# A change to a kernel

A Trainium2 kernel in Tile. Each change is traced through the code before it is run; then its result is given, and at the end why.

## The inputs

From the reference program:

~~~python
kernel_name = 'mk_seq_preln_d1_jaxref_r2_fc97ed'
_drawn_inputs = setup_inputs
def setup_inputs(seed: int=0):
    np.random.seed(seed)
    _w = jnp.asarray
    def _L0_attn_setup():
        import jax, jax.numpy as jnp
        import numpy as np
        EPS = 1e-08
        def unit_projection(x):
            f = jnp.fft.fft(x)
            f = f / (jnp.abs(f) + EPS)
            return jnp.fft.ifft(f).real
        def bind(a, b):
            return jnp.fft.ifft(jnp.fft.fft(a) * jnp.fft.fft(b)).real
        def unbind(s, a):
            return jnp.fft.ifft(jnp.fft.fft(s) * jnp.conj(jnp.fft.fft(a))).real
        key = jax.random.key(seed)
        B, S, D = (4, 2048, 512)
        ks = jax.random.split(key, 7)
        scale = 1.0 / np.sqrt(D)
        x = jax.random.normal(ks[0], (B, S, D), dtype=jnp.float32)
        Wq = jax.random.uniform(ks[1], (D, D), jnp.float32, -scale, scale)
        bq = jax.random.uniform(ks[2], (D,), jnp.float32, -scale, scale)
        Wk = jax.random.uniform(ks[3], (D, D), jnp.float32, -scale, scale)
        bk = jax.random.uniform(ks[4], (D,), jnp.float32, -scale, scale)
        Wv = jax.random.uniform(ks[5], (D, D), jnp.float32, -scale, scale)
        bv = jax.random.uniform(ks[6], (D,), jnp.float32, -scale, scale)
        return {'x': x, 'Wq': Wq, 'bq': bq, 'Wk': Wk, 'bk': bk, 'Wv': Wv, 'bv': bv}
    _L0_attn_in = _L0_attn_setup()
    def _L0_ffn_setup():
        import jax, jax.numpy as jnp
        import numpy as np
        DIM = 512
        DEPTH = 7
        PAR = 8
        N_NODES = 2 ** (DEPTH + 1) - 1
        WIDTH = PAR * N_NODES
        key = jax.random.key(seed)
        k1, k2, k3, k4 = jax.random.split(key, 4)
        init_k = float(np.sqrt(1.0 / DIM))
        init_k2 = float(np.sqrt(1.0 / ((DEPTH + 1) * PAR)))
        oldx = jax.random.normal(k1, (4, 1024, DIM), dtype=jnp.float32)
        W_in = jax.random.uniform(k2, (WIDTH, DIM), jnp.float32, -init_k, init_k)
        b_in = jax.random.uniform(k3, (WIDTH,), jnp.float32, -init_k, init_k)
        W_out = jax.random.uniform(k4, (DIM, WIDTH), jnp.float32, -init_k2, init_k2)
        return {'oldx': oldx, 'W_in': W_in, 'b_in': b_in, 'W_out': W_out}
    _L0_ffn_in = _L0_ffn_setup()
    _d = {'L0_attn_x': _L0_attn_in['x'], 'L0_attn_Wq': _L0_attn_in['Wq'], 'L0_attn_bq': _L0_attn_in['bq'], 'L0_attn_Wk': _L0_attn_in['Wk'], 'L0_attn_bk': _L0_attn_in['bk'], 'L0_attn_Wv': _L0_attn_in['Wv'], 'L0_attn_bv': _L0_attn_in['bv'], 'L0_ffn_W_in': _L0_ffn_in['W_in'], 'L0_ffn_b_in': _L0_ffn_in['b_in'], 'L0_ffn_W_out': _L0_ffn_in['W_out']}
    _x0 = _d['L0_attn_x']
    _d['L0_attn_x'] = jax.random.normal(jax.random.fold_in(jax.random.key(seed), 1), (2, 4096, 512), dtype=_x0.dtype)
    del _x0
    return _d
def setup_inputs(seed=0):
    import zlib
    import numpy as np
    out = dict(_drawn_inputs(seed))
    spreads = {}
    factors = {'L0_ffn_b_in': 5.354}
    for name, (base, spread) in spreads.items():
        noise = np.random.default_rng([zlib.crc32(name.encode()), seed]).standard_normal(out[name].shape)
        drawn = base * np.exp(spread * noise) if base else spread * noise
        out[name] = jnp.asarray(drawn.astype(out[name].dtype))
    for name, factor in factors.items():
        out[name] = (out[name] * factor).astype(out[name].dtype)
    return out
~~~

## The kernel

This version passes the check below.

~~~python
import math
from contextlib import ExitStack
import numpy as np
import concourse.bass as bass
import concourse.tile as tile
from concourse import mybir
from concourse._compat import with_exitstack
F32 = mybir.dt.float32
F16 = mybir.dt.float16
BF16 = mybir.dt.bfloat16
I32 = mybir.dt.int32
AF = mybir.ActivationFunctionType
ALU = mybir.AluOpType
P = 128
D = 512
NB, SEQ = 2, 4096
C = 256
TT = C // P
NCH = NB * SEQ // C
CPB = SEQ // C
NT = 8
NINT, NLEAF = 127, 128
SX = 2.0 ** 10
SW = 2.0 ** 10
ISL = 1.0 / (SX * SW)
SA = 2.0 ** 6
ISO = 1.0 / (SA * SW)
SO = 2.0 ** 3
SG = 2.0 ** 18
ISY = 1.0 / (SO * SG)
BIG = 2.0 ** 14
EPS_U = 1e-8
EPS_LN = 1e-5
NGAT, NPQ, NPL = 7, 2, 2
KEYS = dict(T=46.0, load=-60, ln1=-46, qkv=0, nyq=12, freq=8, freqq=16, freqo=20, idft=30, ffn=46, ffno=52, ffn_d=3,
            ffne=64, leaf=75, leaf_d=10)
def _split16(a):
    hi = a.astype(np.float16)
    lo = (a - hi.astype(np.float64)).astype(np.float16)
    return hi, lo
def _constants():
    n = np.arange(D)
    f = np.arange(D // 2)
    ang = 2 * np.pi * ((np.outer(n, f)) % D) / D
    ft = np.zeros((D, D))
    ft[:, :256] = np.cos(ang)
    ft[:, 256:] = -np.sin(ang)
    ft[:, 256] = (-1.0) ** n
    g = np.zeros((D, D))
    w = np.full(256, 2.0 / D)
    w[0] = 1.0 / D
    g[:256] = w[:, None] * np.cos(ang.T)
    g[256:] = -w[:, None] * np.sin(ang.T)
    g[256] = 0.0
    ghi, glo = _split16(g * SG)
    alt = np.zeros((4, TT, D))
    for t in range(TT):
        alt[2 * t:2 * t + 2, t] = (-1.0) ** n * SG / D
    def anc(level, pos):
        out = []
        for d in range(level):
            a = pos >> (level - d)
            out.append((2 ** d - 1 + a, (pos >> (level - d - 1)) & 1))
        return out
    mi = np.zeros((P, P))
    for level in range(7):
        for pos in range(2 ** level):
            m = 2 ** level - 1 + pos
            for a, right in anc(level, pos):
                mi[a, m] = 1.0 if right else -1.0
                mi[127, m] -= 1.0 if right else 0.0
    ml = np.zeros((P, P))
    for pos in range(128):
        for a, right in anc(7, pos):
            ml[a, pos] = 1.0 if right else -1.0
            ml[127, pos] -= 1.0 if right else 0.0
    import ml_dtypes
    bf = ml_dtypes.bfloat16
    rm = np.full((P, 1), ISL)
    rm[0] = 0.0
    return {
        "c_ft": ft.astype(np.float32),
        "c_ghi": ghi, "c_glo": glo,
        "c_alt": alt.astype(np.float16),
        "c_mint": (mi * BIG / ISL).astype(bf),
        "c_mleaf": ml.astype(bf),
        "c_iota": (np.arange(P)[:, None] + P * np.arange(NT)[None, :]).astype(np.float16),
        "c_rowmask": rm.astype(np.float32),
        "c_tri": np.triu(np.ones((P, P))).astype(np.float16),
        "c_one": np.ones((P, P), np.float16),
        "c_id32": np.eye(P, dtype=np.float32),
        "c_ident": np.eye(P).astype(np.float16),
    }
class View:
    def __init__(self, buf, dummy, chain=()):
        self.buf, self.d, self.chain = buf, dummy, chain
    def __getitem__(self, idx):
        return View(self.buf, self.d[idx], self.chain + (("i", idx),))
    def flat(self):
        names = " ".join(f"a{k}" for k in range(self.d.ndim - 1))
        return View(self.buf, np.broadcast_to(np.int8(0), (self.d.shape[0], int(np.prod(self.d.shape[1:])))),
                    self.chain + (("r", f"p {names} -> p ({names})"),))
    def perm(self, pat, order):
        return View(self.buf, self.d.transpose(order), self.chain + (("r", pat),))
    def bc(self, n):
        p, m = self.d.shape
        return View(self.buf, np.broadcast_to(np.int8(0), (p, n, m)), self.chain + (("b", [p, n, m]),))
    @property
    def n(self):
        return int(np.prod(self.d.shape[1:]))
    @property
    def ap(self):
        t = self.buf.real()
        for op, v in self.chain:
            if op == "i":
                t = t[v]
            elif op == "r":
                t = t.rearrange(v)
            else:
                t = t[:, None, :].to_broadcast(v)
        return t
class Buf:
    def __init__(self, pool, shape, dt, tag, name, bufs, psum):
        self.args = (pool, shape, dt, tag, name, bufs)
        self.psum, self.dt = psum, dt
        self.tile = None
        self.writers, self.readers, self.ops = [], [], []
    def real(self):
        if self.tile is None:
            pool, shape, dt, tag, name, bufs = self.args
            self.tile = pool.tile(shape, dt, name=name, tag=tag, bufs=bufs)
        return self.tile
class Op:
    __slots__ = ("eng", "cost", "fns", "key", "deps", "out", "nd", "ready", "end", "lat", "table", "dma", "start", "name", "issue")
LOG_EXP = "natural_log_exp_and_others"
class Plan:
    ENG = ("pe", "act", "dve", "pool", "sp")
    def __init__(self, nc):
        self.nc = nc
        self.ops = []
        self.tags = {}
        self.base = 0.0
        self.grp = None
    def tile(self, pool, shape, dt, tag, name, bufs=1, psum=False):
        b = Buf(pool, shape, dt, tag, name, bufs, psum)
        lst = self.tags.setdefault((id(pool), tag), [])
        lst.append(b)
        return View(b, np.broadcast_to(np.int8(0), shape))
    def at(self, key):
        self.base = key
    def group(self):
        plan = self
        class G:
            def __enter__(self):
                plan.grp = plan._new("pe")
            def __exit__(self, *a):
                plan.grp = None
        return G()
    def _new(self, eng):
        o = Op()
        o.eng, o.cost, o.fns, o.deps, o.out, o.lat, o.table, o.dma, o.name = eng, 0.0, [], set(), [], 0.0, None, 0.0, None
        o.issue = set()
        o.key = self.base + 1e-5 * len(self.ops)
        self.ops.append(o)
        return o
    def rec(self, eng, cost, fn, w, r, table=None, lat=0.06, dma=0.0):
        o = self.grp if self.grp is not None else self._new(eng)
        o.cost += cost
        o.fns.append(fn)
        o.table, o.lat, o.dma = table, lat, dma
        o.name = o.name or (list(w) + list(r))[0].buf.args[4]
        for v in list(w) + list(r):
            b = v.buf
            if b.ops[-1:] != [o]:
                b.ops.append(o)
        for v in r:
            o.deps.update(v.buf.writers)
            v.buf.readers.append(o)
        for v in w:
            b = v.buf
            o.deps.update(b.readers)
            if b.readers:
                b.readers, b.writers = [], []
            if b.psum:
                o.deps.update(b.writers)
            b.writers.append(o)
        o.deps.discard(o)
        return o
    def mm(self, out, lhs, rhs, start, stop, cols=None):
        n = cols or rhs.n
        f = 4 if lhs.buf.dt == F32 else 1
        self.rec("pe", max(0.061, f * (n / 2400 + 0.008)),
                 lambda: self.nc.tensor.matmul(out.ap, lhs.ap, rhs.ap, start=start, stop=stop, skip_group_check=True),
                 [out], [lhs, rhs])
    def act(self, out, src, func, bias=None, scale=None, table=None, accum=None):
        kw, r, w = {}, [src], [out]
        c = 0.132 if src.buf.psum else 0.173
        for k, v in (("bias", bias), ("scale", scale)):
            if isinstance(v, View):
                r.append(v)
                c += 0.09
        if accum is not None:
            w.append(accum)
        def fn():
            kw = {}
            if bias is not None:
                kw["bias"] = bias.ap if isinstance(bias, View) else bias
            if scale is not None:
                kw["scale"] = scale.ap if isinstance(scale, View) else scale
            if accum is not None:
                kw["accum_out"] = accum.ap
            self.nc.scalar.activation(out.ap, src.ap, func, **kw)
        self.rec("act", c + out.n / 1400, fn, w, r, table=table)
    def dve(self, method, out, *args, extra_w=(), fast=False, **kw):
        views = [a for a in args if isinstance(a, View)]
        n = max([out.n] + [v.n for v in views])
        def fn():
            getattr(self.nc.vector, method)(
                out.ap, *[a.ap if isinstance(a, View) else a for a in args],
                **{k: (v.ap if isinstance(v, View) else v) for k, v in kw.items()})
        w = [out] + [v for v in kw.values() if isinstance(v, View)]
        self.rec("dve", 0.063 + n / (1920 if fast else 960), fn, w, views)
    def dma(self, fn, w, r, nbytes):
        self.rec("sp", 0.06, fn, w, r, lat=2.0, dma=nbytes / 360e3)
    def load(self, out, src, nbytes):
        self.dma(lambda: self.nc.sync.dma_start(out.ap, src), [out], [], nbytes)
    def order(self, switch=1.3, penalty=8.0):
        import heapq
        for lst in self.tags.values():
            for k in range(1, len(lst)):
                first = lst[k].ops[0]
                after = lst[k - 1].ops[0]
                if k >= lst[k].args[5]:
                    first.deps.update(lst[k - lst[k].args[5]].ops)
                first.deps.discard(first)
                if after is not first and after not in first.deps:
                    first.issue.add(after)
        for o in self.ops:
            o.nd = len(o.deps) + len(o.issue)
            o.ready = 0.0
            for d in o.deps:
                d.out.append((o, True))
            for d in o.issue:
                d.out.append((o, False))
        pend = {e: [] for e in self.ENG}
        avail = {e: [] for e in self.ENG}
        free = {e: 0.0 for e in self.ENG}
        num = {id(o): k for k, o in enumerate(self.ops)}
        for o in self.ops:
            if o.nd == 0:
                heapq.heappush(pend[o.eng], (0.0, num[id(o)], o))
        table, dma_free, done = None, 0.0, []
        total = len(self.ops)
        while len(done) < total:
            best = None
            for e in self.ENG:
                t = free[e]
                if not avail[e]:
                    if not pend[e]:
                        continue
                    t = max(t, pend[e][0][0])
                if best is None or t < best[0]:
                    best = (t, e)
            t, e = best
            while pend[e] and pend[e][0][0] <= t + 1e-9:
                _, k, o = heapq.heappop(pend[e])
                heapq.heappush(avail[e], (o.key, k, o))
            cost = 0.0
            if e == "act":
                pick = min(avail[e], key=lambda q: (q[0] + (penalty if q[2].table not in (None, table) else 0.0), q[1]))
                avail[e].remove(pick)
                heapq.heapify(avail[e])
                o = pick[2]
                if o.table not in (None, table):
                    table = o.table
                    cost = switch
                    if table == LOG_EXP:
                        o.fns.insert(0, lambda: self.nc.scalar.preload_act_table_set(LOG_EXP))
            else:
                o = heapq.heappop(avail[e])[2]
            o.start = t
            free[e] = t + cost + o.cost
            o.end = free[e] + o.lat
            if o.dma:
                dma_free = max(dma_free, free[e]) + o.dma
                o.end = dma_free + o.lat
            done.append(o)
            for c, data in o.out:
                c.nd -= 1
                c.ready = max(c.ready, o.end if data else o.start + 1e-4)
                if c.nd == 0:
                    heapq.heappush(pend[c.eng], (c.ready, num[id(c)], c))
        self.span = max(o.end for o in done)
        done.sort(key=lambda o: o.start)
        return done
    def emit(self, tc):
        with tc.manual_schedule():
            for o in self.order():
                for fn in o.fns:
                    fn()
@with_exitstack
def body(ctx: ExitStack, tc: tile.TileContext, a, out, NCH=NCH, K=None):
    nc = tc.nc
    p = Plan(nc)
    wp = ctx.enter_context(tc.tile_pool(name="wp", bufs=1))
    sp = ctx.enter_context(tc.tile_pool(name="sp", bufs=1))
    dp = ctx.enter_context(tc.tile_pool(name="dp", bufs=1, space=bass.MemoryType.DRAM))
    pp = ctx.enter_context(tc.tile_pool(name="pp", bufs=1, space=bass.MemoryType.PSUM))
    K = {**KEYS, **(K or {})}
    def W(shape, dt, name):
        return p.tile(wp, shape, dt, name, name)
    def tl(shape, dt, tag, name, bufs=1):
        return p.tile(sp, shape, dt, tag, f"{tag}_{name}", bufs)
    def ps(shape, dt, tag, name, bufs=1):
        return p.tile(pp, shape, dt, tag, f"{tag}_{name}", bufs, psum=True)
    def const(name, shape, dt):
        t = W(shape, dt, name)
        p.load(t, a[name], 2e4)
        return t
    p.at(-1000)
    rowmask = const("c_rowmask", [P, 1], F32)
    small = W([P, 4], F32, "small")
    for k, v in enumerate((EPS_U, EPS_LN, 0.0, math.log(SX))):
        p.dve("memset", small[:, k:k + 1], v)
    eps_u, eps_ln, zero, lnsx = (small[:, k:k + 1] for k in range(4))
    nrow = W([65, C], F32, "nrow")
    p.dve("memset", nrow, 0.0)
    wq_h, wq_l = W([P, 4, 3 * D], F16, "wq_h"), W([P, 4, 3 * D], F16, "wq_l")
    wi_h, wi_l = W([P, 4, NT * P], F16, "wi_h"), W([P, 4, NT * P], F16, "wi_l")
    wo_h, wo_l = W([P, NT, D], F16, "wo_h"), W([P, NT, D], F16, "wo_l")
    g_h, g_l = W([P, 4, D], F16, "g_h"), W([P, 4, D], F16, "g_l")
    table = p.tile(dp, [NT * NLEAF, 2 * D], F32, "table", "table")
    bq, bi = W([P, 12], F32, "bq"), W([P, 16], F32, "bi")
    st = {}
    def fold(src, bias, nm):
        raw = tl([P, 2, D], F32, "gat", nm, NGAT)
        p.load(raw[:, 0], src, P * D * 4)
        u = tl([P, 2], F32, "u", nm, 4)
        p.dve("reduce_sum", u[:, 0:1], raw[:, 0], axis=mybir.AxisListType.X)
        p.dve("tensor_scalar", u[:, 1:2], bias, u[:, 0:1], 1.0 / D, ALU.subtract, ALU.mult)
        return raw, u
    def prologue_qkv():
        ftc = tl([P, 4, D], F32, "big", "ft")
        for m in (1, 2, 0):
            p.at(-900 + 10 * ((m + 2) % 3))
            ws = tl([P, 4, D], F32, ("E1", "x1")[m % 2], f"w{m}", (1, 3)[1 - m % 2]) if 0 else None
            ws = []
            for e in range(4):
                raw, u = fold(a["w_qkv"][m, e * P:(e + 1) * P, :], bq[:, m * 4 + e:m * 4 + e + 1], f"wq{m}{e}")
                p.dve("tensor_scalar", raw[:, 1], raw[:, 0], u[:, 1:2], None, ALU.add, fast=True)
                ws.append(raw[:, 1])
            if m == 1:
                p.load(ftc, a["c_ft"].rearrange("(k p) n -> p k n", p=P), D * D * 4)
            for d in range(4):
                pt = ps([P, D], F32, "pq", f"w{m}{d}", NPQ)
                with p.group():
                    for e in range(4):
                        p.mm(pt, ws[e][:, d * P:(d + 1) * P], ftc[:, e], e == 0, e == 3)
                hi = wq_h[:, d, m * D:(m + 1) * D]
                p.act(hi, pt, AF.Copy, scale=SW)
                p.dve("scalar_tensor_tensor", wq_l[:, d, m * D:(m + 1) * D], pt, SW, hi, ALU.mult, ALU.subtract)
    def prologue_in(m):
        raw, u = fold(a["w_in"][m * P:(m + 1) * P, :], bi[:, m:m + 1], f"wi{m}")
        if m < NT:
            hi = tl([P, D], F16, "n_hi", f"wi{m}", 2)
            lo = tl([P, D], F16, "n_lo", f"wi{m}", 2)
            p.dve("tensor_scalar", raw[:, 1], raw[:, 0], u[:, 1:2], SW, ALU.add, ALU.mult, fast=True)
            p.act(hi, raw[:, 1], AF.Copy)
            p.dve("tensor_tensor", lo, raw[:, 1], hi, ALU.subtract)
            transpose(wi_h[:, :, m * P:(m + 1) * P], hi)
            transpose(wi_l[:, :, m * P:(m + 1) * P], lo)
        else:
            r = m - NT
            p.dve("tensor_scalar", raw[:, 1], raw[:, 0], u[:, 1:2], None, ALU.add, fast=True)
            p.dma(lambda: nc.sync.dma_start(table[r * P:(r + 1) * P, 0:D].ap, raw[:, 1].ap), [table], [raw], P * D * 4)
    def prologue_out(m):
        raw = tl([P, 2, D], F32, "gat", f"wo{m}", NGAT)
        p.load(raw[:, 0], a["w_out"][m * P:(m + 1) * P, :], P * D * 4)
        p.act(wo_h[:, m, :], raw[:, 0], AF.Copy, scale=SW)
        p.dve("scalar_tensor_tensor", wo_l[:, m, :], raw[:, 0], SW, wo_h[:, m, :], ALU.mult, ALU.subtract)
    def transpose(dst, src):
        p.dma(lambda: nc.sync.dma_start_transpose(dst.ap, src.ap), [dst], [src], P * D * 2 * 1.3)
    def norm_coef(i, t, tag, mean, var, scale=1.0):
        rs = tl([P, 2], F32, f"{tag}_rs", f"{i}{t}", 4)
        p.act(rs[:, 0:1], var, AF.Ln, bias=eps_ln, scale=scale, table=LOG_EXP)
        p.act(rs[:, 0:1], rs[:, 0:1], AF.Exp, bias=lnsx, scale=-0.5, table=LOG_EXP)
        p.dve("scalar_tensor_tensor", rs[:, 1:2], mean, -1.0, rs[:, 0:1], ALU.mult, ALU.mult)
        p.dve("tensor_scalar", rs[:, 1:2], rs[:, 1:2], SX, None, ALU.add)
        return rs
    def norm_split(i, t, x, rs, tag, xs_bufs, xh, xl):
        xs = tl([P, D], F32, f"{tag}_xs", f"{i}{t}", xs_bufs)
        p.act(xs, x, AF.Identity, bias=rs[:, 1:2], scale=rs[:, 0:1])
        hi = tl([P, D], F16, "n_hi", f"{tag}{i}{t}", 2)
        lo = tl([P, D], F16, "n_lo", f"{tag}{i}{t}", 2)
        p.act(hi, xs, AF.Copy)
        p.dve("tensor_tensor", lo, xs, hi, ALU.subtract)
        transpose(xh[:, :, t * P:(t + 1) * P], hi)
        transpose(xl[:, :, t * P:(t + 1) * P], lo)
        return xs
    def bn(i, t, x, tag):
        b = tl([P, 8], F32, f"{tag}_bn", f"{i}{t}", 4)
        p.dve("bn_stats", b[:, 0:6], x)
        p.dve("bn_aggr", b[:, 6:8], b[:, 0:6])
        return b[:, 6:7], b[:, 7:8]
    def stage_ln1(i):
        s = st.setdefault(i, {})
        x = tl([P, TT, D], F32, "x", i, 2)
        p.at(i * K["T"] + K["load"])
        p.load(x, a["x"][i * C:(i + 1) * C, :].rearrange("(t p) d -> p t d", p=P), C * D * 4)
        p.at(i * K["T"] + K["ln1"])
        s["x"] = x
        s["xh1"], s["xl1"] = (tl([P, 4, C], F16, g, i, 2) for g in ("n1_th", "n1_tl"))
        for t in range(TT):
            mean, var = bn(i, t, x[:, t], "n1")
            rs = norm_coef(i, t, "n1", mean, var)
            norm_split(i, t, x[:, t], rs, "n1", 2, s["xh1"], s["xl1"])
    def project(pt, wh, wl, col, xh, xl, first):
        n = 0
        with p.group():
            for w, x in ((wh, xh), (wl, xh), (wh, xl)):
                for k in range(4):
                    p.mm(pt, w[:, k, col:col + P], x[:, k, :], first and n == 0, n == 11)
                    n += 1
    def stage_qkv(i):
        s = st[i]
        p.at(i * K["T"] + K["qkv"])
        s["E"] = {}
        for m in (1, 2, 0):
            e = tl([P, 2, 2, C], F32, f"E{m}", i, 1)
            for ri in range(2):
                pt = ps([P, 2, C], F32, "pq", f"{i}_{m}{ri}", NPQ)
                for ft in range(2):
                    project(pt[:, ft], wq_h, wq_l, m * D + ri * 256 + ft * P, s["xh1"], s["xl1"], ft == 0)
                if ri == 0:
                    p.act(e[:, 0], pt, AF.Copy, scale=ISL)
                else:
                    p.act(e[:, 1, 0], pt[:, 0], AF.Copy, scale=rowmask)
                    p.act(e[:, 1, 1], pt[:, 1], AF.Copy, scale=ISL)
                    p.act(nrow[32 * m:32 * m + 1], pt[0:1, 0], AF.Copy, scale=ISL)
            s["E"][m] = e
    def mul(o, x, y):
        p.dve("tensor_tensor", o, x, y, ALU.mult)
    def stage_freq(i):
        s = st[i]
        first = i % CPB == 0
        E = {m: View(e.buf, np.broadcast_to(np.int8(0), (P, 2, 2 * C)), e.chain + (("r", "p r f c -> p r (f c)"),))
             for m, e in s["E"].items()}
        eq, ek, ev = E[0], E[1], E[2]
        p.at(i * K["T"] + K["freq"])
        sq = tl([P, 2, 2, 2 * C], F32, "big", f"sq{i}", 1)
        m2 = tl([P, 2, 2 * C], F32, "m2", i, 1)
        for j, e in ((0, ek), (1, ev)):
            p.act(sq[:, j], e, AF.Square)
        p.dve("tensor_tensor", m2, sq[:, :, 0], sq[:, :, 1], ALU.add)
        ln = lambda v, **kw: p.act(v, v, AF.Ln, table=LOG_EXP, **kw)
        ex = lambda v, **kw: p.act(v, v, AF.Exp, table=LOG_EXP, bias=zero, **kw)
        ln(m2, bias=zero)
        ex(m2, scale=0.5)
        ln(m2, bias=eps_u)
        y = tl([P, 2 * C], F32, "y", i, 1)
        p.dve("tensor_tensor", y, m2[:, 0], m2[:, 1], ALU.add)
        ex(y, scale=-1.0)
        mul(ek, ek, y.bc(2))
        pr = tl([P, 2, 2, 2 * C], F32, "big", f"pr{i}", 1)
        mul(pr[:, 0], ek, ev)
        mul(pr[:, 1, 0], ek[:, 0], ev[:, 1])
        mul(pr[:, 1, 1], ek[:, 1], ev[:, 0])
        sm = tl([P, 2, 2, C], F32, "sm", i, 1)
        for ri in range(2):
            for ft in range(2):
                c0 = slice(ft * C, (ft + 1) * C)
                init = 0.0 if first else st["sc"][:, ri, ft:ft + 1]
                p.dve("tensor_tensor_scan", sm[:, ri, ft], pr[:, ri, 0, c0], pr[:, ri, 1, c0], init,
                      ALU.add, ALU.subtract if ri == 0 else ALU.add)
        sc = tl([P, 2, 2], F32, "sc", i, 2)
        p.dve("tensor_copy", sc, sm[:, :, :, C - 1])
        st["sc"] = sc
        smf = View(sm.buf, np.broadcast_to(np.int8(0), (P, 2, 2 * C)), sm.chain + (("r", "p r f c -> p r (f c)"),))
        p.at(i * K["T"] + K["freqq"])
        sqq = tl([P, 2, 2 * C], F32, "sqq", i, 1)
        mq = tl([P, 2 * C], F32, "mq", i, 1)
        p.act(sqq, eq, AF.Square)
        p.dve("tensor_tensor", mq, sqq[:, 0], sqq[:, 1], ALU.add)
        ln(mq, bias=zero)
        ex(mq, scale=0.5)
        ln(mq, bias=eps_u)
        ex(mq, scale=-1.0)
        p.dve("scalar_tensor_tensor", eq, eq, SO, mq.bc(2), ALU.mult, ALU.mult)
        p.at(i * K["T"] + K["freqo"])
        po = tl([P, 2, 2, 2 * C], F32, "big", f"po{i}", 1)
        mul(po[:, 0], smf, eq)
        mul(po[:, 1, 0], smf[:, 1], eq[:, 0])
        mul(po[:, 1, 1], smf[:, 0], eq[:, 1])
        p.dve("tensor_tensor", sqq[:, 0], po[:, 0, 0], po[:, 0, 1], ALU.add)
        p.dve("tensor_tensor", sqq[:, 1], po[:, 1, 0], po[:, 1, 1], ALU.subtract)
        oh, ol = tl([P, 4, C], F16, "oh", i, 1), tl([P, 4, C], F16, "ol", i, 1)
        p.act(oh.flat(), sqq.flat(), AF.Copy)
        p.dve("tensor_tensor", ol.flat(), sqq.flat(), oh.flat(), ALU.subtract)
        s["oh"], s["ol"] = oh, ol
    def stage_nyq(i):
        s = st[i]
        first = i % CPB == 0
        p.at(i * K["T"] + K["nyq"])
        pt = ps([P, TT, 65], F32, "pm", f"t{i}", 1)
        for t in range(TT):
            p.rec("pe", 0.12, (lambda t: lambda: nc.tensor.transpose(
                pt[:, t].ap, nrow[:, t * P:(t + 1) * P].ap, id32[:65, :65].ap))(t), [pt], [nrow, id32])
        nt = tl([P, 3, TT], F32, "nt", i, 2)
        p.dve("tensor_copy", nt, pt[:, :, 0:65:32].perm("p t x -> p x t", (0, 2, 1)))
        n2 = nt.flat()
        ab = tl([P, 3 * TT], F32, "n_ab", i, 2)
        p.dve("scalar_tensor_tensor", ab, n2, -1.0, n2, ALU.mult, ALU.max)
        p.dve("tensor_scalar", ab, ab, EPS_U, None, ALU.add)
        p.dve("reciprocal", ab, ab)
        un = tl([P, 3, TT], F32, "n_un", i, 2)
        mul(un.flat(), n2, ab)
        pn = tl([P, TT], F32, "n_pn", i, 2)
        mul(pn, un[:, 1], un[:, 2])
        hl = tl([P, 2, TT], F16, "n_hl", i, 2)
        p.dve("tensor_copy", hl[:, 0], pn)
        p.dve("tensor_tensor", hl[:, 1], pn, hl[:, 0], ALU.subtract)
        pm = ps([P, 2, 2, TT], F32, "pm", f"c{i}", 1)
        p.mm(pm[:, 0].flat(), tri, hl.flat(), True, True)
        p.mm(pm[:, 1].flat(), one, hl.flat(), True, True)
        cs = tl([P, 2, 2, TT], F32, "n_cs", i, 2)
        p.dve("tensor_copy", cs, pm)
        c2 = tl([P, 2, TT], F32, "n_c2", i, 2)
        p.dve("tensor_tensor", c2, cs[:, :, 0], cs[:, :, 1], ALU.add)
        carry = zero if first else st["nc"]
        sn = tl([P, TT], F32, "n_sn", i, 2)
        ncar = tl([P, 1], F32, "n_car", i, 2)
        p.dve("tensor_tensor", sn[:, 0:1], c2[:, 0, 0:1], carry, ALU.add)
        p.dve("scalar_tensor_tensor", sn[:, 1:2], c2[:, 0, 1:2], c2[:, 1, 0:1], carry, ALU.add, ALU.add)
        p.dve("scalar_tensor_tensor", ncar, c2[:, 1, 0:1], c2[:, 1, 1:2], carry, ALU.add, ALU.add)
        st["nc"] = ncar
        p.dve("scalar_tensor_tensor", sn, sn, SO, un[:, 0], ALU.mult, ALU.mult)
        oh = tl([P, TT, 2], F16, "n_oh", i, 2)
        p.dve("tensor_copy", oh[:, :, 0], sn)
        p.dve("tensor_tensor", oh[:, :, 1], sn, oh[:, :, 0], ALU.subtract)
        pr = ps([P, P], F32, "pm", f"r{i}", 1)
        p.mm(pr[:4], oh.flat(), ident, True, True)
        nr = tl([4, P], F16, "n_nr", i, 2)
        p.act(nr, pr[:4], AF.Copy)
        s["nr"] = nr
    def stage_idft(i):
        s = st[i]
        x1 = tl([P, TT, D], F32, "x1", i, 3)
        s["x1"] = x1
        s["xs"] = []
        s["xh2"], s["xl2"] = (tl([P, 4, C], F16, g, i, 2) for g in ("n2_th", "n2_tl"))
        for t in range(TT):
            p.at(i * K["T"] + K["idft"])
            py = ps([P, D], F32, "po", f"y{i}_{t}", 2)
            c0 = slice(t * P, (t + 1) * P)
            n = 0
            with p.group():
                for k in range(4):
                    for o, g in ((s["oh"], g_h), (s["oh"], g_l), (s["ol"], g_h)):
                        p.mm(py, o[:, k, c0], g[:, k, :], n == 0, False)
                        n += 1
                p.mm(py, s["nr"], alt[:, t], False, True)
            p.dve("scalar_tensor_tensor", x1[:, t], py, ISY, s["x"][:, t], ALU.mult, ALU.add)
            mean, var = bn(i, t, x1[:, t], "n2")
            rs = norm_coef(i, t, "n2", mean, var)
            s["xs"].append(norm_split(i, t, x1[:, t], rs, "n2", 4, s["xh2"], s["xl2"]))
    def stage_ffn(i):
        s = st[i]
        po = [ps([P, D], F32, "po", f"f{i}_{t}", 2) for t in range(TT)]
        s["idx"] = []
        npr = NT // 2
        for pr in range(npr):
            p.at(i * K["T"] + K["ffn"] + pr * K["ffn_d"])
            pl = ps([P, 2, C], F32, "pl", f"{i}_{pr}", NPL)
            for j in range(2):
                project(pl[:, j], wi_h, wi_l, (2 * pr + j) * P, s["xh2"], s["xl2"], j == 0)
            dec = tl([P, 2, C], BF16, "dec", f"{i}_{pr}", 2)
            p.dve("tensor_scalar", dec.flat(), pl.flat(), 0.0, None, ALU.is_gt)
            p.mm(pl.flat(), mint, dec.flat(), False, True)
            a32 = tl([P, 2, C], F32, "a32", f"{i}_{pr}", 2)
            p.act(a32, pl, AF.Silu, scale=ISL, table="silu")
            ah, al = tl([P, 2, C], F16, "ah", f"{i}_{pr}", 4), tl([P, 2, C], F16, "al", f"{i}_{pr}", 4)
            p.act(ah, a32, AF.Copy, scale=SA)
            p.dve("scalar_tensor_tensor", al, a32, SA, ah, ALU.mult, ALU.subtract)
            pv = ps([P, 2, C], F32, "pv", f"{i}_{pr}", 1)
            p.mm(pv.flat(), mleaf, dec.flat(), True, True)
            oneh = tl([P, 2, C], F16, "oneh", f"{i}_{pr}", 1)
            p.act(oneh, pv, AF.Relu, bias=1.0)
            pi = ps([P, 2, TT], F32, "pm", f"i{i}_{pr}", 1)
            with p.group():
                for j in range(2):
                    for t in range(TT):
                        p.mm(pi[:, j, t:t + 1], oneh[:, j, t * P:(t + 1) * P],
                             iota[:, 2 * pr + j:2 * pr + j + 1], True, True)
            idx = tl([P, 2, TT], I32, "idx", f"{i}_{pr}", 8)
            p.dve("tensor_copy", idx, pi)
            s["idx"].append(idx)
            p.at(i * K["T"] + K["ffno"] + pr * K["ffn_d"])
            for t in range(TT):
                with p.group():
                    for j in range(2):
                        for n, (o, w) in enumerate(((ah, wo_h), (ah, wo_l), (al, wo_h))):
                            p.mm(po[t], o[:, j, t * P:(t + 1) * P], w[:, 2 * pr + j, :],
                                 pr == 0 and j == 0 and n == 0, pr == npr - 1 and j == 1 and n == 2)
        p.at(i * K["T"] + K["ffne"])
        for t in range(TT):
            p.dve("scalar_tensor_tensor", s["x1"][:, t], po[t], ISO, s["x1"][:, t], ALU.mult, ALU.add)
    def stage_leaf(i):
        s = st[i]
        y0 = s["x1"]
        q = 0
        for h in range(0, NT, 4):
            for t in range(TT):
                p.at(i * K["T"] + K["leaf"] + q * K["leaf_d"])
                q += 1
                dot = tl([P, 8], F32, "dot", f"{i}{t}{h}", 3)
                gs = []
                for r in range(h, h + 4):
                    g = tl([P, 2 * D], F32, "gat", f"{i}_{t}{r}", NGAT)
                    idx = s["idx"][r // 2]
                    def gather(g=g, idx=idx, r=r, t=t):
                        nc.gpsimd.indirect_dma_start(
                            out=g.ap, out_offset=None, in_=table.ap,
                            in_offset=bass.IndirectOffsetOnAxis(ap=idx[:, r % 2, t:t + 1].ap, axis=0),
                            bounds_check=NT * NLEAF - 1)
                    p.rec("pool", 1.04, gather, [g], [idx, table], lat=2.0, dma=P * 2 * D * 4 / 360e3)
                    gs.append(g)
                    dump = tl([P, D], BF16, "dump", f"{i}_{t}{r}", 1)
                    p.dve("tensor_tensor_reduce", dump, g[:, 0:D], s["xs"][t], 1.0 / SX, 0.0, ALU.mult, ALU.add,
                          accum_out=dot[:, r - h:r - h + 1])
                p.act(dot[:, 4:8], dot[:, 0:4], AF.Silu, table="silu")
                for r in range(4):
                    p.dve("scalar_tensor_tensor", y0[:, t], gs[r][:, D:], dot[:, 4 + r:5 + r], y0[:, t],
                          ALU.mult, ALU.add)
        p.dma(lambda: nc.sync.dma_start(out[i * C:(i + 1) * C, :].rearrange("(t p) d -> p t d", p=P), y0.ap),
              [], [y0], C * D * 4)
        del st[i]
    p.load(bq, a["b_qkv"], 6e3)
    prologue_qkv()
    p.at(-800)
    mint = const("c_mint", [P, P], BF16)
    mleaf = const("c_mleaf", [P, P], BF16)
    iota = const("c_iota", [P, NT], F16)
    tri = const("c_tri", [P, P], F16)
    one = const("c_one", [P, P], F16)
    ident = const("c_ident", [P, P], F16)
    id32 = const("c_id32", [P, P], F32)
    alt = const("c_alt", [4, TT, D], F16)
    p.load(g_h, a["c_ghi"].rearrange("(k p) n -> p k n", p=P), D * D * 2)
    p.load(g_l, a["c_glo"].rearrange("(k p) n -> p k n", p=P), D * D * 2)
    p.load(bi, a["b_in"], 8e3)
    p.at(-700)
    for m in range(NT):
        prologue_in(m)
        prologue_out(m)
    p.at(-600)
    for m in range(NT, 2 * NT):
        prologue_in(m)
    p.dma(lambda: nc.sync.dma_start(table[:, D:2 * D].ap, a["w_out"][NT * P:, :]), [table], [], 4e6)
    for i in range(-2, NCH + 1):
        if 0 <= i + 2 < NCH:
            stage_ln1(i + 2)
        if 0 <= i + 1 < NCH:
            stage_qkv(i + 1)
        if 0 <= i < NCH:
            stage_ffn(i)
        if 0 <= i + 1 < NCH:
            stage_nyq(i + 1)
            stage_freq(i + 1)
            stage_idft(i + 1)
        if 0 <= i - 1 < NCH:
            stage_leaf(i - 1)
    p.emit(tc)
    body.span = p.span
def _layout(inp):
    g = {k: np.asarray(v) for k, v in inp.items()}
    x = g["L0_attn_x"].reshape(NB * SEQ, D)
    w = np.stack([g["L0_attn_Wq"], g["L0_attn_Wk"], g["L0_attn_Wv"]])
    b = np.stack([g["L0_attn_bq"], g["L0_attn_bk"], g["L0_attn_bv"]])
    wi = g["L0_ffn_W_in"].reshape(NT, 255, D)
    bi = g["L0_ffn_b_in"].reshape(NT, 255)
    wo = np.ascontiguousarray(g["L0_ffn_W_out"].T).reshape(NT, 255, D)
    f32 = np.float32
    pad = np.zeros((NT, 1, D), f32)
    def order(m):
        return np.concatenate([np.concatenate([m[:, :NINT], pad], 1).reshape(-1, D),
                               m[:, NINT:].reshape(-1, D)], 0)
    bp = np.concatenate([np.concatenate([bi[:, :NINT], np.ones((NT, 1), f32)], 1).reshape(-1),
                         bi[:, NINT:].reshape(-1)])
    return {
        "x": x, "w_qkv": w, "b_qkv": np.ascontiguousarray(b.reshape(12, P).T),
        "w_in": order(wi), "b_in": np.ascontiguousarray(bp.reshape(16, P).T), "w_out": order(wo),
    }
def kernel(**inputs):
    import concourse.bacc as bacc
    from concourse.bass_utils import run_bass_kernel_spmd
    nc = bacc.Bacc("TRN2", target_bir_lowering=False, num_devices=1)
    arrays = {k: np.ascontiguousarray(v) for k, v in {**_layout(inputs), **_constants()}.items()}
    aps = {k: nc.dram_tensor(k, v.shape, mybir.dt.from_np(v.dtype), kind="ExternalInput").ap()
           for k, v in arrays.items()}
    out = nc.dram_tensor("out", (NB * SEQ, D), F32, kind="ExternalOutput").ap()
    with tile.TileContext(nc) as tc:
        body(tc, aps, out)
    r = run_bass_kernel_spmd(nc, [arrays], core_ids=[0])
    return r.results[0]["out"].reshape(NB, SEQ, D)
~~~

## The check

Each version is built for the chip and then run in the instruction-level simulator with its race detector on. The run must end, and the outputs must be finite and agree with the reference within bounds. A version can fail by a data race, a semaphore race, a deadlock, NaN or inf, wrong values, a read of memory that it has not written, or a refusal by the build. The simulator fills memory that was never written with NaN and refuses most reads of bytes that still belong to an earlier tile. Tile gives a tile its slot at its first write; tiles of one tag take their slots in the order in which the code first writes them, while other ready work may be reordered; a deadlock over slots is found when the kernel is built.

## Change 1, to the kernel above

~~~diff
--- before.py
+++ after.py
@@ -46,16 +46,16 @@
     ft[:, :256] = np.cos(ang)
     ft[:, 256:] = -np.sin(ang)
     ft[:, 256] = (-1.0) ** n
-    g = np.zeros((D, D))
-    w = np.full(256, 2.0 / D)
+    m = np.arange(257)
+    w = np.full((256, 1), 2.0 / D)
     w[0] = 1.0 / D
-    g[:256] = w[:, None] * np.cos(ang.T)
-    g[256:] = -w[:, None] * np.sin(ang.T)
-    g[256] = 0.0
+    g = np.zeros((256, D))
+    g[:, :257] = w * np.cos(2 * np.pi * (np.outer(f, m) % D) / D)
+    g[:, 257:] = -w * np.sin(2 * np.pi * (np.outer(f, m[1:256]) % D) / D)
     ghi, glo = _split16(g * SG)
-    alt = np.zeros((4, TT, D))
+    alt = np.zeros((4, TT, 257))
     for t in range(TT):
-        alt[2 * t:2 * t + 2, t] = (-1.0) ** n * SG / D
+        alt[2 * t:2 * t + 2, t] = (-1.0) ** m * SG / D
     def anc(level, pos):
         out = []
         for d in range(level):
@@ -132,7 +132,6 @@
         return self.tile
 class Op:
     __slots__ = ("eng", "cost", "fns", "key", "deps", "out", "nd", "ready", "end", "lat", "table", "dma", "start", "name", "issue")
-LOG_EXP = "natural_log_exp_and_others"
 class Plan:
     ENG = ("pe", "act", "dve", "pool", "sp")
     def __init__(self, nc):
@@ -163,7 +162,7 @@
         o.key = self.base + 1e-5 * len(self.ops)
         self.ops.append(o)
         return o
-    def rec(self, eng, cost, fn, w, r, table=None, lat=0.06, dma=0.0):
+    def rec(self, eng, cost, fn, w, r, table=None, lat=0.13, dma=0.0):
         o = self.grp if self.grp is not None else self._new(eng)
         o.cost += cost
         o.fns.append(fn)
@@ -220,6 +219,10 @@
                 **{k: (v.ap if isinstance(v, View) else v) for k, v in kw.items()})
         w = [out] + [v for v in kw.values() if isinstance(v, View)]
         self.rec("dve", 0.063 + n / (1920 if fast else 960), fn, w, views)
+    def pool(self, method, out, *args, cost=0.2):
+        views = [a for a in args if isinstance(a, View)]
+        self.rec("pool", cost, lambda: getattr(self.nc.gpsimd, method)(
+            out.ap, *[a.ap if isinstance(a, View) else a for a in args]), [out], views)
     def dma(self, fn, w, r, nbytes):
         self.rec("sp", 0.06, fn, w, r, lat=2.0, dma=nbytes / 360e3)
     def load(self, out, src, nbytes):
@@ -274,8 +277,6 @@
                 if o.table not in (None, table):
                     table = o.table
                     cost = switch
-                    if table == LOG_EXP:
-                        o.fns.insert(0, lambda: self.nc.scalar.preload_act_table_set(LOG_EXP))
             else:
                 o = heapq.heappop(avail[e])[2]
             o.start = t
@@ -320,15 +321,15 @@
     p.at(-1000)
     rowmask = const("c_rowmask", [P, 1], F32)
     small = W([P, 4], F32, "small")
-    for k, v in enumerate((EPS_U, EPS_LN, 0.0, math.log(SX))):
+    for k, v in enumerate((EPS_U, -0.5, 0.0)):
         p.dve("memset", small[:, k:k + 1], v)
-    eps_u, eps_ln, zero, lnsx = (small[:, k:k + 1] for k in range(4))
+    eps_u, mhalf, zero = (small[:, k:k + 1] for k in range(3))
     nrow = W([65, C], F32, "nrow")
     p.dve("memset", nrow, 0.0)
     wq_h, wq_l = W([P, 4, 3 * D], F16, "wq_h"), W([P, 4, 3 * D], F16, "wq_l")
     wi_h, wi_l = W([P, 4, NT * P], F16, "wi_h"), W([P, 4, NT * P], F16, "wi_l")
     wo_h, wo_l = W([P, NT, D], F16, "wo_h"), W([P, NT, D], F16, "wo_l")
-    g_h, g_l = W([P, 4, D], F16, "g_h"), W([P, 4, D], F16, "g_l")
+    g_h, g_l = W([P, 2, D], F16, "g_h"), W([P, 2, D], F16, "g_l")
     table = p.tile(dp, [NT * NLEAF, 2 * D], F32, "table", "table")
     bq, bi = W([P, 12], F32, "bq"), W([P, 16], F32, "bi")
     st = {}
@@ -380,13 +381,16 @@
         p.dve("scalar_tensor_tensor", wo_l[:, m, :], raw[:, 0], SW, wo_h[:, m, :], ALU.mult, ALU.subtract)
     def transpose(dst, src):
         p.dma(lambda: nc.sync.dma_start_transpose(dst.ap, src.ap), [dst], [src], P * D * 2 * 1.3)
-    def norm_coef(i, t, tag, mean, var, scale=1.0):
-        rs = tl([P, 2], F32, f"{tag}_rs", f"{i}{t}", 4)
-        p.act(rs[:, 0:1], var, AF.Ln, bias=eps_ln, scale=scale, table=LOG_EXP)
-        p.act(rs[:, 0:1], rs[:, 0:1], AF.Exp, bias=lnsx, scale=-0.5, table=LOG_EXP)
-        p.dve("scalar_tensor_tensor", rs[:, 1:2], mean, -1.0, rs[:, 0:1], ALU.mult, ALU.mult)
-        p.dve("tensor_scalar", rs[:, 1:2], rs[:, 1:2], SX, None, ALU.add)
-        return rs
+    def norm_coef(i, t, tag, x):
+        c = tl([P, 5], F32, f"{tag}_c", f"{i}{t}", 4)
+        dump = tl([P, D], BF16, "dump_a", f"{tag}{i}{t}", 1)
+        p.act(dump, x, AF.Copy, accum=c[:, 0:1])
+        p.pool("tensor_scalar", c[:, 1:2], c[:, 0:1], -1.0 / D, None, ALU.mult)
+        p.act(dump, x, AF.Square, bias=c[:, 1:2], accum=c[:, 2:3])
+        p.pool("tensor_scalar", c[:, 2:3], c[:, 2:3], 1.0 / (D * SX * SX), EPS_LN / (SX * SX), ALU.mult, ALU.add)
+        p.pool("tensor_tensor", c[:, 3:4], c[:, 2:3], mhalf, ALU.pow, cost=0.5)
+        p.pool("tensor_scalar", c[:, 4:5], c[:, 1:2], c[:, 3:4], SX, ALU.mult, ALU.add)
+        return c[:, 3:5]
     def norm_split(i, t, x, rs, tag, xs_bufs, xh, xl):
         xs = tl([P, D], F32, f"{tag}_xs", f"{i}{t}", xs_bufs)
         p.act(xs, x, AF.Identity, bias=rs[:, 1:2], scale=rs[:, 0:1])
@@ -397,11 +401,6 @@
         transpose(xh[:, :, t * P:(t + 1) * P], hi)
         transpose(xl[:, :, t * P:(t + 1) * P], lo)
         return xs
-    def bn(i, t, x, tag):
-        b = tl([P, 8], F32, f"{tag}_bn", f"{i}{t}", 4)
-        p.dve("bn_stats", b[:, 0:6], x)
-        p.dve("bn_aggr", b[:, 6:8], b[:, 0:6])
-        return b[:, 6:7], b[:, 7:8]
     def stage_ln1(i):
         s = st.setdefault(i, {})
         x = tl([P, TT, D], F32, "x", i, 2)
@@ -411,8 +410,7 @@
         s["x"] = x
         s["xh1"], s["xl1"] = (tl([P, 4, C], F16, g, i, 2) for g in ("n1_th", "n1_tl"))
         for t in range(TT):
-            mean, var = bn(i, t, x[:, t], "n1")
-            rs = norm_coef(i, t, "n1", mean, var)
+            rs = norm_coef(i, t, "n1", x[:, t])
             norm_split(i, t, x[:, t], rs, "n1", 2, s["xh1"], s["xl1"])
     def project(pt, wh, wl, col, xh, xl, first):
         n = 0
@@ -448,18 +446,18 @@
         eq, ek, ev = E[0], E[1], E[2]
         p.at(i * K["T"] + K["freq"])
         sq = tl([P, 2, 2, 2 * C], F32, "big", f"sq{i}", 1)
-        m2 = tl([P, 2, 2 * C], F32, "m2", i, 1)
+        m2 = tl([P, 3, 2 * C], F32, "m2", i, 1)
+        sqq = tl([P, 2, 2 * C], F32, "sqq", i, 1)
         for j, e in ((0, ek), (1, ev)):
             p.act(sq[:, j], e, AF.Square)
-        p.dve("tensor_tensor", m2, sq[:, :, 0], sq[:, :, 1], ALU.add)
-        ln = lambda v, **kw: p.act(v, v, AF.Ln, table=LOG_EXP, **kw)
-        ex = lambda v, **kw: p.act(v, v, AF.Exp, table=LOG_EXP, bias=zero, **kw)
-        ln(m2, bias=zero)
-        ex(m2, scale=0.5)
-        ln(m2, bias=eps_u)
-        y = tl([P, 2 * C], F32, "y", i, 1)
-        p.dve("tensor_tensor", y, m2[:, 0], m2[:, 1], ALU.add)
-        ex(y, scale=-1.0)
+        p.dve("tensor_tensor", m2[:, 0:2], sq[:, :, 0], sq[:, :, 1], ALU.add)
+        p.act(sqq, eq, AF.Square)
+        p.dve("tensor_tensor", m2[:, 2], sqq[:, 0], sqq[:, 1], ALU.add)
+        p.act(m2, m2, AF.Sqrt, bias=zero, table="sqrt")
+        p.act(m2, m2, AF.Ln, bias=eps_u, table="ln")
+        p.dve("tensor_tensor", m2[:, 1], m2[:, 0], m2[:, 1], ALU.add)
+        p.act(m2[:, 1:3], m2[:, 1:3], AF.Exp, scale=-1.0, bias=zero, table="exp")
+        y, mq = m2[:, 1], m2[:, 2]
         mul(ek, ek, y.bc(2))
         pr = tl([P, 2, 2, 2 * C], F32, "big", f"pr{i}", 1)
         mul(pr[:, 0], ek, ev)
@@ -477,14 +475,6 @@
         st["sc"] = sc
         smf = View(sm.buf, np.broadcast_to(np.int8(0), (P, 2, 2 * C)), sm.chain + (("r", "p r f c -> p r (f c)"),))
         p.at(i * K["T"] + K["freqq"])
-        sqq = tl([P, 2, 2 * C], F32, "sqq", i, 1)
-        mq = tl([P, 2 * C], F32, "mq", i, 1)
-        p.act(sqq, eq, AF.Square)
-        p.dve("tensor_tensor", mq, sqq[:, 0], sqq[:, 1], ALU.add)
-        ln(mq, bias=zero)
-        ex(mq, scale=0.5)
-        ln(mq, bias=eps_u)
-        ex(mq, scale=-1.0)
         p.dve("scalar_tensor_tensor", eq, eq, SO, mq.bc(2), ALU.mult, ALU.mult)
         p.at(i * K["T"] + K["freqo"])
         po = tl([P, 2, 2, 2 * C], F32, "big", f"po{i}", 1)
@@ -554,14 +544,21 @@
             c0 = slice(t * P, (t + 1) * P)
             n = 0
             with p.group():
-                for k in range(4):
-                    for o, g in ((s["oh"], g_h), (s["oh"], g_l), (s["ol"], g_h)):
-                        p.mm(py, o[:, k, c0], g[:, k, :], n == 0, False)
-                        n += 1
-                p.mm(py, s["nr"], alt[:, t], False, True)
-            p.dve("scalar_tensor_tensor", x1[:, t], py, ISY, s["x"][:, t], ALU.mult, ALU.add)
-            mean, var = bn(i, t, x1[:, t], "n2")
-            rs = norm_coef(i, t, "n2", mean, var)
+                for h, c1 in ((0, slice(0, 257)), (2, slice(257, D))):
+                    n = 0
+                    for k in range(2):
+                        for o, g in ((s["oh"], g_h), (s["oh"], g_l), (s["ol"], g_h)):
+                            p.mm(py[:, c1], o[:, h + k, c0], g[:, k, c1], h == 0 and n == 0, n == 5)
+                            n += 1
+                    if h == 0:
+                        p.mm(py[:, c1], s["nr"], alt[:, t], False, True)
+            xi, xo = s["x"][:, t], x1[:, t]
+            stt = lambda o, u, sc, v: p.dve("scalar_tensor_tensor", o, u, sc, v, ALU.mult, ALU.add)
+            stt(xo[:, 0:256], py[:, 0:256], ISY, xi[:, 0:256])
+            stt(xo[:, 256:D], py[:, 1:257], ISY, xi[:, 256:D])
+            stt(xo[:, 1:256], py[:, 257:D], ISY, xo[:, 1:256])
+            stt(xo[:, 256:511], py[:, 257:D], -ISY, xo[:, 256:511])
+            rs = norm_coef(i, t, "n2", x1[:, t])
             s["xs"].append(norm_split(i, t, x1[:, t], rs, "n2", 4, s["xh2"], s["xl2"]))
     def stage_ffn(i):
         s = st[i]
@@ -644,7 +641,7 @@
     one = const("c_one", [P, P], F16)
     ident = const("c_ident", [P, P], F16)
     id32 = const("c_id32", [P, P], F32)
-    alt = const("c_alt", [4, TT, D], F16)
+    alt = const("c_alt", [4, TT, 257], F16)
     p.load(g_h, a["c_ghi"].rearrange("(k p) n -> p k n", p=P), D * D * 2)
     p.load(g_l, a["c_glo"].rearrange("(k p) n -> p k n", p=P), D * D * 2)
     p.load(bi, a["b_in"], 8e3)
@@ -671,14 +668,17 @@
             stage_leaf(i - 1)
     p.emit(tc)
     body.span = p.span
+def _feature_order():
+    return np.concatenate([np.arange(256), np.arange(511, 255, -1)])
 def _layout(inp):
     g = {k: np.asarray(v) for k, v in inp.items()}
-    x = g["L0_attn_x"].reshape(NB * SEQ, D)
-    w = np.stack([g["L0_attn_Wq"], g["L0_attn_Wk"], g["L0_attn_Wv"]])
+    perm = _feature_order()
+    x = g["L0_attn_x"].reshape(NB * SEQ, D)[:, perm]
+    w = np.stack([g["L0_attn_Wq"], g["L0_attn_Wk"], g["L0_attn_Wv"]])[:, :, perm]
     b = np.stack([g["L0_attn_bq"], g["L0_attn_bk"], g["L0_attn_bv"]])
-    wi = g["L0_ffn_W_in"].reshape(NT, 255, D)
+    wi = g["L0_ffn_W_in"][:, perm].reshape(NT, 255, D)
     bi = g["L0_ffn_b_in"].reshape(NT, 255)
-    wo = np.ascontiguousarray(g["L0_ffn_W_out"].T).reshape(NT, 255, D)
+    wo = g["L0_ffn_W_out"][perm].T.reshape(NT, 255, D)
     f32 = np.float32
     pad = np.zeros((NT, 1, D), f32)
     def order(m):
@@ -701,4 +701,6 @@
     with tile.TileContext(nc) as tc:
         body(tc, aps, out)
     r = run_bass_kernel_spmd(nc, [arrays], core_ids=[0])
-    return r.results[0]["out"].reshape(NB, SEQ, D)
+    res = np.empty((NB * SEQ, D), np.float32)
+    res[:, _feature_order()] = r.results[0]["out"]
+    return res.reshape(NB, SEQ, D)
~~~

### Trace

1. The diff, hunk by hunk.
- `_constants`: `g` becomes (256, 512), holding 257 cosine and 255 sine columns. `alt` becomes (4, 2, 257).
- `LOG_EXP` and its preload go. The default `lat` becomes 0.13. `Plan.pool` is new.
- `small` holds 1e-8, -0.5 and 0 in columns 0 to 2. `g_h`/`g_l` become [P, 2, D].
- `norm_coef` is rewritten with tags `n1_c`/`n2_c` (4 slots) and `dump_a` (1 slot). `bn` goes.
- `stage_freq`: `m2` becomes [P, 3, 2C] and absorbs `y` and `mq`. `sqq` is allocated earlier. Sqrt, Ln and Exp are used.
- `stage_idft`: two column ranges in one `py` bank, then four combining adds.
- The host permutes features on input and undoes this on output.

2. Constants. `m = np.arange(257)` is later reassigned by the `anc` loops, but only after `alt` is filled. `g[:, 257:]` has 255 columns and `m[1:256]` has 255 entries. `w` is (256,1) and broadcasts. `c_ghi` as "(k p) n -> p k n" with p=128 gives k=2, which is `g_h`'s shape. The largest entry is 2/512·2^18 = 1024, and `alt` is 512, so both fit fp16. Shapes close.

3. `Plan.pool` and `small`. Arguments are positional, as for DVE: `tensor_scalar` takes out, in, scalar1, scalar2, op0 and op1. Columns 0 to 2 are memset, and column 3 is never read. Leftover uses of `eps_ln`, `lnsx`, `ln(`, `ex(`, `bn(` or `LOG_EXP`? None is left: the only callers were the replaced lines, and the remaining `table="silu"` is a plain label. Without the preload, the ScalarE activations rely on automatic table loads; the Trainium skill's ScalarE page says a pass puts a load before every activation that needs one.

4. `norm_coef` arithmetic. c0 = Σx, c1 = -mean, c2 = Σ(x-mean)². Then c2 becomes c2/(D·SX²) + eps/SX² = (var+eps)/SX². Its power -0.5 is SX·rstd, in c3. c4 = -mean·c3 + SX. `c[:, 3:5]` is therefore (scale, bias), as the old `rs` was. Each column is written before it is read.

5. Legality of these operations. All Pool operands are fp32 SBUF, [P,1], so GpSimd's lack of PSUM access does not bite. `ALU.pow` in a GpSimd `tensor_tensor` is a new operation; the Trainium skill does not say whether it is accepted. This stays a risk for the build. The accumulator outputs `c[:, 0:1]` and `c[:, 2:3]` are F32 while the dump is BF16. Would the sum be taken after rounding to BF16? The Trainium skill's activation-table page says the accumulator output adds the fp32 results along the free dim, so the statistics stay fp32.

6. Ordering in `norm_coef`. The planner adds no WAW edge between two SBUF writes without a read between. The chain: act1 writes c; pool1 reads and writes c; act2 reads c as bias and writes c; the three later Pool operations each read and write c. Every link is a read of the last writer, and `Identity` reads c after the last one. `dump` is written by act1 and act2 and never read; act2 is ordered through pool1. The next `dump_a` tile's first operation depends on all operations of the previous one. Closed.

7. `stage_freq`. `m2[:, 0:2]` gets |k|², |v|² and `m2[:, 2]` gets |q|². Sqrt over all three reads `m2`, so it waits for both writers. Ln with eps_u follows, then column 1 = column 0 + column 1, then `Exp(-…)` over columns 1 and 2. Thus y = 1/((|k|+eps)(|v|+eps)) and mq = 1/(|q|+eps), as before. `y.bc(2)` now starts from a sliced view of shape (P, 512); the chain indexes first and then inserts the broadcast dimension, and `p, m` unpacks.

8. Can the `m2[:, 2]` write run before the `m2[:, 0:2]` write, which carries the slot dependency? No edge joins them. The former needs `sqq`, which needs E0 of chunk i. E0 has one slot, so it waits for all operations on E0 of i-1, the `po` products included. `po(i-1)` follows `pr(i-1)` through the one-slot tag `big`, and follows the multiply by mq. So every use of `m2(i-1)` is over, whichever of the two writes comes first. The one-slot `sqq` likewise waits for the `oh`/`ol` operations of i-1.

9. IDFT matmuls. `oh` index is ri·2+ft, so h=0 takes the real parts (0,1) and h=2 the imaginary parts (2,3), each with `g[:, 0..1]`. Columns 0..256 and 257..511 make 512 fp32, one bank. Only the first matmul has start=True, on columns 0:257. The Trainium skill's PSUM page says this clears the bits of the whole bank on the written quadrants; the first h=2 matmul then finds bits clear at 257..511 and overwrites. With h=0, `n == 5` sets stop and the `alt` matmul adds with start=False; stop has no effect on the bits. All of it is one PE group operation. Operands agree: `nr` [4,P] against `alt[:, t]` [4,257].

10. Combination. Position 256+j holds feature 511-j = 512-(j+1). The even part is `py[:, 1+j]`, matching `py[:, 1:257]` into 256:512. For j=255 this is feature 256, from py[256]. The odd part for feature n is py[256+n]: n=1..255 into 1:256 with plus; j=0..254 into 256:511 takes py[257+j], index n=j+1, with minus. Features 0 and 256 get no odd part, since their sine is zero. The Nyquist sign (-1)^n is the same for 512-n. Each `scalar_tensor_tensor` has one PSUM tensor input and one SBUF tensor input, which VectorE permits.

11. Ordering of the four adds. Adds 3 and 4 read and write x1, so add 3 waits for adds 1 and 2, and add 4 for add 3. Add 1 of t=1 waits for the t=0 readers. Could add 2 of chunk i precede add 1, which alone waits for x1(i-3)'s store? y(i) follows ffn(i-1). That needs both `norm_split(i-1)` results, whose 4-slot `n2_xs` waits for all dots of leaf(i-3). What remains of leaf(i-3) is a Silu, four adds and the store, with keys far lower, against a whole FFN stage (4 × 48 matmuls in projections alone). The order holds with tens of microseconds to spare in the planner's model.

12. Permutation. x columns, qkv input columns, W_in columns and W_out rows are all permuted by `perm`. Output features of qkv stay natural, so `c_ft` remains right. Row sums for the bias folding and the norm statistics do not depend on order. `res[:, perm] = out` inverts it. Non-contiguous results pass through `np.ascontiguousarray`.

13. Space and cycles. `g` drops 4 KiB, `y` and `mq` drop 4 KiB, `m2` gains 2 KiB and `dump_a` adds 1 KiB: a net fall. `dump_a` puts n1(i+2) before n2(i+1) in recording order, and their keys, 46(i+1) and 46(i+1)+30, agree. leaf(i-1), which `n2_xs` of i+1 waits for, uses no `dump_a`. No cycle.

14. Weighing. No certain fault was found. The riskiest new access is the second column range of `py`, closed by the start only at `h == 0 and n == 0`. Remaining risks are the acceptance of `ALU.pow` on GpSimd and small numeric shifts at the `is_gt` decisions. The forecast is a pass.

Verdict before the run: it passes the check (chance of passing: 83 in 100).

### Result

The version deadlocked.

~~~text
DeadlockException: Deadlock detected!
Tile x_2_976 (needed by I-977, InstDMACopy from kernel.py::229) is waiting for a slot of tag 'x' of pool 'sp' (bufs=2); all of that tag's slots are held by x_0_118, x_1_120.
Tile pq_1_20_799 (needed by I-800, InstMatmult from kernel.py::192) is waiting for a slot of tag 'pq' of pool 'pp' (bufs=2); all of that tag's slots are held by pq_1_10_689, pq_1_11_709.
Tile E1_1_784 (needed by I-785, InstActivation from kernel.py::211) is waiting for a slot of tag 'E1' of pool 'sp' (bufs=1); all of that tag's slots are held by E1_0_572.
If the tiles on a line above must be live at the same time, raise bufs= for their tag or give some of them another tag.
  line 701, in kernel: with tile.TileContext(nc) as tc:
~~~

## Trying a fix

ACT's I-785 wants a slot for E1_1 while E1_0 holds the only one; PE's I-800 needs pq_1_10 or pq_1_11 evacuated; x_2 is downstream. `order` puts slot dependencies only on `lst[k].ops[0]`, the write of `e[:, 0]`. The writes of `e[:, 1, 0]` and `e[:, 1, 1]` read pq_1_11 and have no edge to it, so they can be emitted ahead, likely I-785. E1_0's readers then wait for activations behind it on ACT. The change sets this off: the joint `AF.Sqrt` on `m2` makes the key/value chain wait for `E0`, so E1_0 is freed later. A repair must keep every operation of a tile behind its first. `order` is the place, since `m2`, `x1`, `po` and the transposed tiles have unordered writers too.

~~~diff
--- before.py
+++ after.py
@@ -239,4 +239,7 @@
                 if after is not first and after not in first.deps:
                     first.issue.add(after)
+                for o in lst[k].ops:
+                    if o is not first:
+                        o.issue.add(first)
         for o in self.ops:
             o.nd = len(o.deps) + len(o.issue)
~~~

Each later operation of a tile now starts after its first one, which itself waits for every user of the slot's former tile, so emission cannot claim a slot early. The new edges follow recording order within one tile, and the leaf stage gains none from a later chunk, so no planner cycle is expected. No tile grows. Left over are `ALU.pow` on GpSimd, hidden so far by the deadlock, and small numeric shifts at the `is_gt` decisions. A pass is likely. Chance of passing: 82 in 100.

The patched version passed the check.

The run confirms that the deadlock is gone and that the build and check accept `ALU.pow` on GpSimd; which copy I-785 is stays a guess. The patched version was not run on a chip. The patch cures the fault, giving up the freedom to start a tile's other operations before its first. "Each later operation of a tile" is too wide: `range(1, len(lst))` skips each tag's first tile, which waits for no slot. "A repair must keep every operation of a tile behind its first" is too strict: giving every write of a tile the slot's dependencies should also serve (not run). That the joint `AF.Sqrt` alone sets the fault off was not tested either; the change also raised the default `lat`, which moves the planner's order.

## Why change 1 failed

Rule, from the check above: a tile takes its slot at its first write, whichever write that is in the emitted order. `rec` adds a writer-to-writer dependency only `if b.psum`, so writes of an SBUF tile with no read between them had none to keep the slot-carrying write in front. The passing kernel had the same gap; there `y` needed no `eq`, and this earlier start likely protected the copies (not run).

On a chip. The build stops while the instructions are being ordered, so no program exists and nothing reaches a chip.

The trace in hindsight. Step 13 closed with "No cycle" after looking only at `dump_a`; no step visited the three writers in `stage_qkv`. Step 8 asked the right question of `m2`, yet stated "E0 has one slot, so it waits for all operations on E0 of i-1", which is true only of `ops[0]`. Its use there survives, because the Square reads E0 after every writer.

The planner's costs show the pressure: one `pq` tile takes 24 × (256/2400 + 0.008), about 2.75 µs, so both tiles for E1_1 take about 5.5 µs. After E0, three table switches at 1.3 (3.9) and Sqrt plus Ln over 1536 elements at about 1.36 each (2.72) already exceed that.

Step 11's "4 × 48 matmuls" is wrong: four pairs of 24 make 96. Step 5's open question on `ALU.pow` is answered by the patched version, which leaves that line alone and passes.

To carry over. When a planner hangs a slot wait on a tile's first recorded operation, check every multi-writer tile, unchanged ones included, for a later writer that can be emitted first. Repeat this when a change moves the planner's order, for example by delaying the release of a slot, whatever the number of slots.
